# A change to a kernel

A Trainium2 kernel in raw Bass. Each change is traced through the code before it is run; then its result is given, and at the end why.

## The inputs

From the reference program:

~~~python
kernel_name = 'mk_conv_preact_d2_conv_nhwc768_r4_8ce5f4'
~~~

The reference program's inputs, by name, type and shape:

~~~text
x: float32 [1, 16, 16, 192]
L0_conv_w_qkv: float32 [576, 192]
L0_conv_b_qkv: float32 [576]
L0_conv_w_pool_q: float32 [3, 3, 1, 16]
L0_conv_w_pool_k: float32 [3, 3, 1, 16]
L0_conv_w_pool_v: float32 [3, 3, 1, 16]
L0_conv_g_q: float32 [16]
L0_conv_b_q: float32 [16]
L0_conv_g_k: float32 [16]
L0_conv_b_k: float32 [16]
L0_conv_g_v: float32 [16]
L0_conv_b_v: float32 [16]
L0_conv_rel_pos_h: float32 [127, 16]
L0_conv_rel_pos_w: float32 [127, 16]
L0_conv_w_proj: float32 [192, 192]
L0_conv_b_proj: float32 [192]
L1_conv_qkv_w: float32 [192, 576]
L1_conv_qkv_b: float32 [576]
L1_conv_FacTu_w: float32 [192, 16]
L1_conv_q_facts_w: float32 [16, 16]
L1_conv_v_facts_w: float32 [16, 16]
L1_conv_FacTv_w: float32 [16, 192]
L1_conv_rel_pos_h: float32 [95, 16]
L1_conv_rel_pos_w: float32 [95, 16]
L1_conv_proj_w: float32 [192, 192]
L1_conv_proj_b: float32 [192]
~~~

## The kernel

This version passes the check below. Parts that the changes do not touch are left out, as marked.

~~~python
from contextlib import ExitStack
import concourse.bass as bass
from concourse import mybir
F32 = mybir.dt.float32
F32R = mybir.dt.float32r
ALU = mybir.AluOpType
ACT = mybir.ActivationFunctionType
AXX = mybir.AxisListType.X
SIDE = 16
TOK = SIDE * SIDE
DIM = 192
HEADS = 12
HD = DIM // HEADS
HALF = DIM // 2
GROUP = 6
QT = TOK // 128
HG = HEADS // 4
PAIRS = HEADS // 2
PARITY = (slice(0, 64), slice(64, 128))
REL = 2 * SIDE - 1
PADDED = SIDE + 2
TAPS = 9
EPS = 1e-5
D_SPLIT = 5
A, B, D, C, E = range(5)
PARTS = {
# ... lines 27 to 32 left out
ROWS = {A: 128, B: 128, D: 128, C: 128, E: 64}
ID0, CEN0, AVG0, SUM0 = 0, 128, 256, 384
NCST = SUM0 + 128
# ... lines 36 to 38 left out
MASK = 63
GRP0 = 65
NVEC = GRP0 + HALF
def q_place(h):
    return (A, h) if h < 8 else (D, h - 8)
def k_place(h):
    return (B, h) if h < 8 else (D, h - 4)
def attention_blocks(nc, x_t, w_qkv0, w_qkv1, consts, hots, vectors, neg_hot, rel, lora, biases, v_bias1, w_proj, w_proj_q, out_t):
    with ExitStack() as ctx:
        def sb(name, shape, dt=F32):
            return ctx.enter_context(nc.sbuf_tensor(name, shape, dt))
        def sem(name):
            return ctx.enter_context(nc.semaphore(name))
        def sems(name):
            return [sem(f"{name}_{b}") for b in range(2)]
# ... lines 54 to 62 left out
        w0 = sb("w0", [HALF, 2, 3 * DIM])
        w1 = sb("w1", [HALF, 2, 3 * DIM])
        cst = sb("cst", [128, NCST])
        vec = sb("vec", [128, NVEC])
# ... lines 67 to 78 left out
        wpq = sb("wpq", [128, 2, DIM])
        taps_m = sb("taps_m", [128, 2, TAPS, 128])
        pick = sb("pick", [128, 4, 8, 64], F32R)
        warm = sb("warm", [128, 128], mybir.dt.bfloat16)
# ... lines 83 to 97 left out
        mx = sb("mx", [128, HG, QT, 66], F32R)
        mt = sb("mt", [128, HG, TOK], F32R)
        pt = sb("pt", [128, HEADS, QT, TOK])
        ones = sb("ones", [128, TOK])
        va = sb("va", [128, QT, HEADS, 32])
        os_ = sb("os_", [128, HG, TOK])
        slog = sb("slog", [128, HG, TOK])
        srec = sb("srec", [128, HG, TOK])
        on = sb("on", [128, HG, TOK])
        bank = [ctx.enter_context(nc.psum_tensor(f"bank{i}", [128, 512], F32)) for i in range(8)]
        ring = [bank[1], bank[4], bank[6], bank[0]]
        key_banks = [bank[2], bank[3], bank[2], bank[3]] * 2 + [bank[2], bank[3], bank[4], bank[0]]
        pick_banks = {(0, 0): (bank[6], bank[0]), (0, 2): (bank[5], bank[5]), (1, 0): (bank[6], bank[0])}
        mt_ps = bank[2][0:66, 0:TOK]
        y_ps = [bank[7][0:HALF, 0:TOK], bank[6][0:HALF, 0:TOK]]
        o_ps = [bank[5][:, 0:TOK], bank[5][:, 0:TOK], bank[1][:, 0:TOK]]
        sum_ps = [bank[5][:, 0:TOK], bank[5][:, 0:TOK], bank[3][:, 0:TOK]]
        qkv_ps = [bank[i][:, 0:TOK] for i in range(5)]
        qkv1_ps = [bank[i][:, 0:TOK] for i in (0, 3, 5)]
        cen_ps = {t: bank[i][:, 0:TOK] for t, i in ((A, 0), (B, 5), (D, 5), (C, 7), (E, 7))}
        var_ps = {t: bank[i][:, c:c + TOK] for t, i, c in ((A, 1, 0), (B, 1, 0), (D, 3, 0), (C, 7, TOK), (E, 7, TOK))}
        turn_ps, group_ps, v_ps = {C: bank[7], E: bank[7]}, bank[4][0:HALF], bank[7]
        ident = cst[:, ID0:ID0 + 128]
        centre = cst[:, CEN0:CEN0 + 128]
        average = cst[:, AVG0:AVG0 + 128]
        group_avg = vec[0:HALF, GRP0:GRP0 + HALF]
        sum_sel = cst[:, SUM0:SUM0 + 128]
        d_x, d_w0, d_cst, d_vec, d_w1 = map(sem, ("d_x", "d_w0", "d_cst", "d_vec", "d_w1"))
        d_nhot, d_rel, d_lora, d_vb, d_wp, d_wpq = map(sem, ("d_nhot", "d_rel", "d_lora", "d_vb", "d_wp", "d_wpq"))
        d_hot = sem("d_hot")
        d_bias = sem("d_bias")
        add_set = sem("add_set")
        x_ones = sem("x_ones")
# ... lines 131 to 145 left out
        lora_w = sem("lora_w")
        w1_set = sem("w1_set")
        padded = sem("padded")
        conv_step = [sem("conv_step_k"), sem("conv_step_d")]
# ... lines 150 to 153 left out
        varied = sem("varied")
        logged = sem("logged")
        rstd_set = sem("rstd_set")
        scaled = sem("scaled")
        full_set = sem("full_set")
        v_turned = sem("v_turned")
        gn_stat, gn_mom, gn_in = map(sems, ("gn_stat", "gn_mom", "gn_in"))
        gn_sum, gn_mean, gn_msq, gn_var, gn_log, gn_rstd = map(
            sems, ("gn_sum", "gn_mean", "gn_msq", "gn_var", "gn_log", "gn_rstd"))
        xn_set = sems("xn_set")
        projected = sems("projected")
        v_proj = sem("v_proj")
        hi_set, lo_set = sems("hi_set"), sems("lo_set")
        picked = sems("picked")
        moved_q, moved_k = sems("moved_q"), sems("moved_k")
        q_rows = {(b, g): sem(f"q_rows_{b}_{g}") for b, g in ((0, 1), (1, 1), (1, 2))}
        k_rows = {(b, g): sem(f"k_rows_{b}_{g}") for b, g in ((0, 1), (1, 1), (1, 2))}
        rel_done = sems("rel_done")
        rel_h, rel_l = sems("rel_h"), sems("rel_l")
        v_set = sems("v_set")
        scored = sems("scored")
        maxed = sems("maxed")
        max_t = sems("max_t")
        max_c = sems("max_c")
        keyed = sems("keyed")
        exped = sems("exped")
        weighed = sems("weighed")
        o_copied = sems("o_copied")
        summed = sems("summed")
        s_logged, s_rec = sems("s_logged"), sems("s_rec")
        normed = sems("normed")
        y_done = sems("y_done")
        x_set = sem("x_set")
        out_ready = sems("out_ready")
        order0 = [A, B, C, D, E]
        order1 = [A, B, D]
        cen_order = [A, B, D, C, E]
        n_cen = {t: i + 1 for i, t in enumerate(cen_order)}
        place3 = {A: 0, B: 1, D: 2}
        n_padded = {t: i + 1 for i, t in enumerate(order0)}
        def unit_rel_dst(g, r, low):
            return r2[64 * r + 32 * low:64 * r + 32 * low + 32, 2 * g:2 * g + 2, :]
        by_dma = ((0, 1), (1, 1), (1, 2))
        def n_moved(b, g):
            return sum((b, k) not in by_dma for k in range(g + 1))
        def ring_bank(g, n):
            return ring[(6 * g + n) % 4]
        def unit_rel_src(g, r):
            return ring_bank(g, r)[0:32, :].rearrange("p (n j) -> p j n", j=2)
        lora_ps = [bank[i][0:HALF, 0:2 * DIM].rearrange("p (t n) -> p t n", t=2) for i in (3, 5)]
        block = ctx.enter_context(nc.Block())
        @block.sync
        def _(sp):
            sp.dma_start(xs[0][0:HALF], x_t.rearrange("(t p) n -> p t n", p=HALF)).then_inc(d_x, 16)
            sp.dma_start(w0[:, :, 0:2 * DIM], w_qkv0.rearrange("(t p) n -> p t n", p=HALF)[:, :, 0:2 * DIM]).then_inc(d_w0, 16)
            sp.dma_start(w0[:, :, 2 * DIM:], w_qkv0.rearrange("(t p) n -> p t n", p=HALF)[:, :, 2 * DIM:]).then_inc(d_w0, 16)
            sp.dma_start(relt[:], rel).then_inc(d_rel, 16)
            sp.dma_start(w1[:], w_qkv1.rearrange("(t p) n -> p t n", p=HALF)).then_inc(d_w1, 16)
            sp.dma_start(vb1[:], v_bias1).then_inc(d_vb, 16)
            sp.dma_start(add_w[HALF:HALF + 1].rearrange("p b t n -> p (b t n)"), biases).then_inc(d_bias, 16)
            def q_by_dma(b, g):
                sp.wait_ge(lo_set[b], 3 if g == 2 else 1)
                for j in range(2):
                    t, i = q_place(4 * g + 2 * j)
                    for k, part in enumerate((hi, hi, lo, lo)):
                        sp.dma_start(q2[k:128:4, 2 * g + j, :].bitcast(F32),
                                     part[16 * i:16 * i + 32, place3[t], :].bitcast(F32)).then_inc(q_rows[b, g], 16)
            def k_by_dma(b, g):
                sp.wait_ge(lo_set[b], 3 if g == 2 else 2)
                for j in range(2):
                    t, i = k_place(4 * g + 2 * j)
                    for k, part in enumerate((hi, lo, hi, lo)):
                        sp.dma_start(k2[k:128:4, 2 * g + j, :].bitcast(F32),
                                     part[16 * i:16 * i + 32, place3[t], :].bitcast(F32)).then_inc(k_rows[b, g], 16)
            for b, g in by_dma:
                q_by_dma(b, g)
                k_by_dma(b, g)
# ... lines 231 to 235 left out
        def _(pool):
# ... lines 237 to 256 left out
            def windows(b):
                for k in (2 * b, 2 * b + 1):
                    row = relt_s[:, k, 0:1]
                    src = bass.AP(row.tensor, row.offset, [list(row.ap[0]), [1, SIDE], [1, SIDE]])
                    first = 16 * (k % 2)
                    pool.tensor_scalar(rel_w[:, k, :, first:first + 16], src, HD ** 0.5, None, ALU.mult).then_inc(rel_set, 1)
# ... lines 263 to 282 left out
            pool.wait_ge(padded, n_padded[E])
            pool.wait_ge(p_sum, TAPS - D_SPLIT)
            convolve_pool(E, 1, 0, TAPS - D_SPLIT - 1, TAPS - D_SPLIT)
            pool.wait_ge(p_sum, 2 * TAPS - D_SPLIT)
            windows(1)
        @block.scalar
        def _(act):
# ... lines 290 to 296 left out
            def group_rstd(b):
                act.wait_ge(gn_var[b], 1)
                act.activation(glog[:], gvar[:], ACT.Ln).then_inc(gn_log[b], 1)
                act.wait_ge(gn_log[b], 1)
                act.activation(grstd[:], glog[:], ACT.Exp, scale=-0.5).then_inc(gn_rstd[b], 1)
            def tile_stats(t):
                r, n = ROWS[t], n_cen[t]
                act.wait_ge(centred, n)
                act.activation(sq[0:r, t, :], cen_ps[t][0:r], ACT.Square).then_inc(squared, 1)
            def tile_rstd(t):
                r, n = ROWS[t], n_cen[t]
                act.wait_ge(varied, n)
                act.activation(lnl[0:r, t, :], var_ps[t][0:r], ACT.Ln, bias=vec[0:r, MASK + 1:MASK + 2]).then_inc(logged, 1)
                act.wait_ge(logged, n)
                act.activation(rstd[0:r, t, :], lnl[0:r, t, :], ACT.Exp, scale=-0.5).then_inc(rstd_set, 1)
            def move_q(b, g):
                act.wait_ge(picked[b], 2 * n_moved(b, g) - 1)
                act.activation(q2[:, 2 * g:2 * g + 2, :], pick_banks[b, g][0][:, :].rearrange("p (j n) -> p j n", j=2),
                               ACT.Copy).then_inc(moved_q[b], 1)
            def move_k(b, g):
                act.wait_ge(picked[b], 2 * n_moved(b, g))
                act.activation(k2[:, 2 * g:2 * g + 2, :], pick_banks[b, g][1][:, :].rearrange("p (j n) -> p j n", j=2),
                               ACT.Copy).then_inc(moved_k[b], 1)
            def rel_high(b, g, r):
                act.wait_ge(rel_done[b], 2 * g + r + 1)
                act.activation(unit_rel_dst(g, r, 0), unit_rel_src(g, r), ACT.Copy).then_inc(rel_h[b], 1)
            def copy_maxima(b, g):
                act.wait_ge(max_t[b], g + 1)
                if b == 0 and g == 0:
                    act.wait_ge(mx_zeroed, 2)
                act.activation(mt[0:66, g, :], mt_ps, ACT.Copy).then_inc(max_c[b], 1)
            def exponentials(b, h):
                act.wait_ge(keyed[b], h + 1)
                act.activation(pt[:, h, :, :], key_banks[h][:, :].rearrange("p (k n) -> p k n", k=QT),
                               ACT.Exp, scale=HD ** -0.5).then_inc(exped[b], 1)
            def o_copy(b, g):
                act.wait_ge(weighed[b], g + 1)
                act.activation(os_[:, g, :], o_ps[g], ACT.Copy).then_inc(o_copied[b], 1)
            def group_tail(b, g):
                act.wait_ge(summed[b], g + 1)
                act.activation(slog[:, g, :], sum_ps[g], ACT.Ln).then_inc(s_logged[b], 1)
                act.wait_ge(s_logged[b], g + 1)
                act.activation(srec[:, g, :], slog[:, g, :], ACT.Exp, scale=-1.0).then_inc(s_rec[b], 1)
            def first_stage(b, between={}):
                move_q(b, 0)
                if 0 in between:
                    between[0]()
                rel_high(b, 0, 0)
                rel_high(b, 0, 1)
                move_k(b, 0)
            def stage(b, s, between={}):
                g = s - 1
                rel_high(b, s, 0)
                copy_maxima(b, g)
                rel_high(b, s, 1)
                if 0 in between:
                    between[0]()
                exponentials(b, 4 * g)
                exponentials(b, 4 * g + 1)
                if g >= 1:
                    o_copy(b, g - 1)
                if 1 in between:
                    between[1]()
                exponentials(b, 4 * g + 2)
                if 2 in between:
                    between[2]()
                exponentials(b, 4 * g + 3)
                if 3 in between:
                    between[3]()
            def last_stage(b):
                group_tail(b, HG - 3)
                copy_maxima(b, HG - 1)
                o_copy(b, HG - 2)
                if b == 0:
                    tile_rstd(E)
                exponentials(b, 4 * (HG - 1))
                exponentials(b, 4 * (HG - 1) + 1)
                exponentials(b, 4 * (HG - 1) + 2)
                if b == 0:
                    v_to_tokens_e()
                exponentials(b, 4 * (HG - 1) + 3)
                group_tail(b, HG - 2)
                group_tail(b, HG - 1)
            def copy_lora():
                act.wait_ge(lora_t, 1)
                act.activation(lo_t[:], bank[5][0:16, 0:2 * DIM].rearrange("p (k n) -> p k n", k=2), ACT.Copy).then_inc(lora_c, 1)
            def set_picks():
                act.wait_ge(zeroed, 2)
                act.wait_ge(d_cst, 16)
                idv = ident.rearrange("p (i c) -> p i c", i=8)
                for v, copies in ((0, (0, 1)), (1, (2, 3)), (2, (0, 2)), (3, (1, 3))):
                    for k in copies:
                        act.activation(pick[:, v, :, k:64:4], idv, ACT.Copy).then_inc(picks_set, 1)
            def pad_tile(i):
                t = order0[i]
                r = ROWS[t]
                act.wait_ge(projected[0], i + 1)
                act.wait_ge(d_vec, 16)
                act.activation(pad[0:r, t, 1:1 + SIDE, 1:1 + SIDE],
                               qkv_ps[i][0:r].rearrange("p (a c) -> p a c", a=SIDE), ACT.Identity,
                               bias=vec[0:r, BQKV0 + t:BQKV0 + t + 1]).then_inc(padded, 1)
            def v_tap_matrices(first, last):
                for k in range(first, last):
                    act.activation(taps_m[:, 1, k, :], centre, ACT.Copy,
                                   scale=vec[:, TAP0 + 9 * C + k:TAP0 + 9 * C + k + 1]).then_inc(vtaps_set, 1)
            def high(t):
                act.wait_ge(full_set, n_cen[t])
                act.activation(hi[:, place3[t], :], full[:, t, :], ACT.Copy).then_inc(hi_set[0], 1)
            def v_to_tokens_e():
                act.wait_ge(v_turned, 2)
                act.wait_ge(ones_set, 1)
                act.activation(va[:, :, 8:12, 0:HD],
                               turn_ps[E][:, 0:QT * HD * 4].rearrange("p (q h c) -> p q h c", q=QT, c=HD), ACT.Copy).then_inc(v_set[0], 1)
# ... lines 410 to 414 left out
            v_tap_matrices(0, 5)
            tile_stats(A)
            v_tap_matrices(5, 7)
            tile_rstd(A)
            v_tap_matrices(7, TAPS)
            copy_lora()
            pad_tile(2)
            pad_tile(3)
            high(A)
            tile_stats(B)
            pad_tile(4)
            tile_rstd(B)
            first_stage(0, {0: lambda: high(B)})
            tile_stats(D)
            def d_and_c():
                high(D)
                tile_stats(C)
            stage(0, 1, {0: lambda: tile_rstd(D), 1: d_and_c, 2: lambda: move_q(0, 2)})
            stage(0, 2, {0: lambda: tile_rstd(C), 3: lambda: tile_stats(E)})
            last_stage(0)
            for t in range(2):
                act.wait_ge(gn_stat[1], t + 1)
                act.activation(xs[1][0:HALF, t, :], y_ps[t], ACT.Copy).then_inc(x_set, 1)
            group_rstd(1)
            def high1(t):
                i = order1.index(t)
                act.wait_ge(projected[1], i + 1)
                act.activation(hi[:, place3[t], :], qkv1_ps[i], ACT.Identity,
                               bias=vec[:, BQKV1 + place3[t]:BQKV1 + place3[t] + 1]).then_inc(hi_set[1], 1)
            high1(A)
            high1(B)
            first_stage(1)
            high1(D)
            stage(1, 1)
            stage(1, 2)
            last_stage(1)
            act.wait_ge(y_done[1], 2)
            act.activation(xs[2][0:HALF, 1, :], y_ps[1], ACT.Copy).then_inc(out_ready[1], 1)
        @block.vector
        def _(dve):
            def stream(b, t):
                return xs[0][0:HALF, t, :] if b == 0 else y_ps[t]
            def group_norm_in(b):
                if b == 0:
                    dve.wait_ge(d_x, 16)
                for t in range(2):
                    if b == 1:
                        dve.wait_ge(y_done[0], t + 1)
                    dve.bn_stats(stats[:, t, :], stream(b, t)).then_inc(gn_stat[b], 1)
                for t in range(2):
                    dve.wait_ge(gn_stat[b], t + 1)
                    dve.bn_aggr(mom[:, t, :], stats[:, t, :]).then_inc(gn_mom[b], 1)
                dve.wait_ge(gn_mom[b], 2)
                dve.tensor_tensor(sums[:], mom[:, :, 0], mom[:, :, 0], ALU.mult).then_inc(gn_in[b], 1)
            def group_norm_out(b):
# ... lines 470 to 477 left out
                for t in range(2):
                    if b == 1:
                        dve.wait_ge(x_set, t + 1)
                    dve.tensor_scalar(xn[:, t, :], stream(b, t), gmean[:, t:t + 1], grstd[:, t:t + 1],
                                      ALU.subtract, ALU.mult).then_inc(xn_set[b], 1)
            def normalise(t):
                r, n = ROWS[t], n_cen[t]
                dve.wait_ge(rstd_set, n)
                dve.tensor_tensor(nrm[0:r, t, :], cen_ps[t][0:r], rstd[0:r, t, :], ALU.mult).then_inc(scaled, 1)
                dve.wait_ge(scaled, n)
                dve.tensor_scalar(full[0:r, t, :], nrm[0:r, t, :], vec[0:r, LNG0 + t:LNG0 + t + 1],
                                  vec[0:r, LNB0 + t:LNB0 + t + 1], ALU.mult, ALU.add).then_inc(full_set, 1)
            def move_k(b, g):
                dve.wait_ge(picked[b], 2 * n_moved(b, g))
                dve.tensor_copy(k2[:, 2 * g:2 * g + 2, :], pick_banks[b, g][1][:, :].rearrange("p (j n) -> p j n", j=2)).then_inc(moved_k[b], 1)
            def rel_low(b, g, r):
                dve.wait_ge(rel_h[b], 2 * g + r + 1)
                dve.tensor_tensor(unit_rel_dst(g, r, 1), unit_rel_src(g, r), unit_rel_dst(g, r, 0).bitcast(F32),
                                  ALU.subtract).then_inc(rel_l[b], 1)
            def maximum(b, h):
                dve.wait_ge(scored[b], h + 1)
                if b == 0 and h == 0:
                    dve.wait_ge(mx_zeroed, 1)
                dve.tensor_reduce(mx[:, h // 4, :, 64 * (h % 2) + h % 4 // 2], ring_bank(h // 4, 2 + h % 4)[:, :].rearrange("p (q n) -> p q n", q=QT),
                                  AXX, ALU.max).then_inc(maxed[b], 1)
            def o_norm(b, g):
                dve.wait_ge(s_rec[b], g + 1)
                if g == HG - 1:
                    dve.wait_ge(weighed[b], g + 1)
                dve.tensor_tensor(on[:, g, :], o_ps[g] if g == HG - 1 else os_[:, g, :], srec[:, g, :],
                                  ALU.mult).then_inc(normed[b], 1)
            def stage(b, s, between={}):
                rel_low(b, s, 0)
                rel_low(b, s, 1)
                if 0 in between:
                    between[0]()
                maximum(b, 4 * s)
                maximum(b, 4 * s + 1)
                if 1 in between:
                    between[1]()
                maximum(b, 4 * s + 2)
                maximum(b, 4 * s + 3)
# ... lines 520 to 524 left out
            dve.wait_ge(d_vec, 16)
            for k in range(TAPS):
                dve.tensor_scalar(taps_m[:, 0, k, :], centre, vec[:, TAP0 + 9 * A + k:TAP0 + 9 * A + k + 1], None,
                                  ALU.mult).then_inc(qtaps_set, 1)
# ... lines 529 to 536 left out
            def taps(t, first, last):
                s = (B, D).index(t)
                dst = conv[:, s, :].rearrange("p (a c) -> p a c", a=SIDE)
                for k in range(first, last):
                    src = pad[:, t, k // 3:k // 3 + SIDE, k % 3:k % 3 + SIDE]
                    w = vec[:, TAP0 + 9 * t + k:TAP0 + 9 * t + k + 1]
                    if k == 0:
                        dve.wait_ge(padded, n_padded[t])
                        dve.tensor_scalar(dst, src, w, None, ALU.mult).then_inc(conv_step[s], 1)
                    else:
                        dve.wait_ge(conv_step[s], k)
                        dve.scalar_tensor_tensor(out=dst, in0=src, scalar=w, in1=dst, op0=ALU.mult,
                                                 op1=ALU.add).then_inc(conv_step[s], 1)
            def add_lora(k):
                dve.wait_ge(d_w1, 16)
                dve.wait_ge(lora_w, k + 1)
                for_w = w1[:, :, 2 * DIM * k:2 * DIM * k + DIM]
                dve.tensor_tensor(for_w, lora_ps[k], for_w, ALU.add).then_inc(w1_set, 1)
            def low(t):
                i = place3[t]
                dve.wait_ge(hi_set[0], i + 1)
                dve.tensor_tensor(lo[:, i, :], full[:, t, :], hi[:, i, :].bitcast(F32), ALU.subtract).then_inc(lo_set[0], 1)
            taps(B, 0, TAPS)
            normalise(A)
            dve.wait_ge(d_nhot, 16)
            dve.tensor_copy(ident_r[:], ident).then_inc(id_set, 1)
# ... lines 563 to 565 left out
            def k_in():
                normalise(B)
                low(B)
            def v_to_tokens():
                dve.wait_ge(ones_set, 1)
                dve.wait_ge(v_turned, 1)
                dve.tensor_copy(va[:, :, 0:8, 0:HD],
                                turn_ps[C][:, 0:QT * HD * 8].rearrange("p (q h c) -> p q h c", q=QT, c=HD)).then_inc(v_set[0], 1)
            k_in()
            stage(0, 0, {0: lambda: taps(D, 3, D_SPLIT)})
            add_lora(0)
            stage(0, 1, {0: lambda: normalise(D), 1: lambda: low(D)})
            move_k(0, 2)
            stage(0, 2, {0: lambda: normalise(C), 1: v_to_tokens})
            normalise(E)
            o_norm(0, HG - 3)
            o_norm(0, HG - 2)
            o_norm(0, HG - 1)
            group_norm_in(1)
            group_norm_out(1)
            add_lora(1)
            def low1(t):
                i = order1.index(t)
                dve.wait_ge(hi_set[1], i + 1)
                dve.scalar_tensor_tensor(out=lo[:, place3[t], :], in0=qkv1_ps[i],
                                         scalar=vec[:, BQKV1 + place3[t]:BQKV1 + place3[t] + 1],
                                         in1=hi[:, place3[t], :].bitcast(F32), op0=ALU.add, op1=ALU.subtract).then_inc(lo_set[1], 1)
            def v_in():
                dve.wait_ge(d_vb, 16)
                dve.wait_ge(v_proj, 1)
                for q in range(QT):
                    dve.tensor_tensor(va[:, q, :, 0:HD],
                                      v_ps[:, q * DIM:(q + 1) * DIM].rearrange("p (h c) -> p h c", h=HEADS),
                                      vb1[:].rearrange("p (h c) -> p h c", h=HEADS), ALU.add).then_inc(v_set[1], 1)
            low1(A)
            low1(B)
            stage(1, 0, {0: lambda: low1(D)})
            v_in()
            stage(1, 1)
            stage(1, 2)
            o_norm(1, HG - 3)
            o_norm(1, HG - 2)
            o_norm(1, HG - 1)
            dve.wait_ge(y_done[1], 1)
            dve.tensor_copy(xs[2][0:HALF, 0, :], y_ps[0]).then_inc(out_ready[0], 1)
        @block.tensor
        def _(pe):
            warm_row = warm[:, 0:1]
            warm_again = bass.AP(warm_row.tensor, warm_row.offset, [list(warm_row.ap[0]), [0, 4], [1, 128]])
            def warm_up(n, to=bank[6]):
                for _ in range(n):
                    pe.matmul(to[:, :], warm[:], warm_again, start=True, stop=True)
            def group_sums(b):
                pe.wait_ge(gn_in[b], 1)
                if b == 0:
                    pe.wait_ge(d_vec, 16)
                pe.matmul(group_ps[:, 0:4], group_avg, mom[:].rearrange("p t k -> p (t k)"), start=True, stop=False)
                pe.matmul(group_ps[:, 1:4:2], group_avg, sums[:], start=False, stop=True).then_inc(gn_sum[b], 1)
            def project(b, i, t, w):
                for n, (p, col, width) in enumerate(PARTS[t]):
                    for k in range(2):
                        if i == 0:
                            pe.wait_ge(xn_set[b], k + 1)
                            if b == 1:
                                pe.wait_ge(w1_set, 1)
                        mm = pe.matmul((qkv_ps if b == 0 else qkv1_ps)[i][p:p + width, :], w[:, k, col:col + width], xn[:, k, :],
                                       start=(k == 0), stop=(k == 1))
                mm.then_inc(projected[b], 1)
            def convolve(t, v, first, last):
                r = ROWS[t]
                if first == 0:
                    pe.wait_ge(padded, order0.index(t) + 1)
                for k in range(first, last):
                    pe.wait_ge(vtaps_set if v else qtaps_set, k + 1)
                    mm = pe.matmul(cen_ps[t][0:r, :], taps_m[:, v, k, 0:r],
                                   pad[:, t, k // 3:k // 3 + SIDE, k % 3:k % 3 + SIDE],
                                   start=(k == 0), stop=(k == TAPS - 1))
                    if k == TAPS - 1:
                        mm.then_inc(centred, 1)
            def variance(t):
                r = ROWS[t]
                pe.wait_ge(squared, n_cen[t])
                if t == D:
                    pe.wait_ge(w1_set, 1)
                pe.matmul(var_ps[t][0:r, :], average[0:r, 0:r], sq[0:r, t, :], start=True, stop=True).then_inc(varied, 1)
            def centre_tile(t):
                r = ROWS[t]
                if t == B:
                    pe.wait_ge(conv_step[0], TAPS)
                    pe.wait_ge(lora_c, 1)
                    parts = [conv[:, 0, :]]
                elif t == D:
                    pe.wait_ge(full_set, n_cen[B])
                    pe.wait_ge(conv_step[1], D_SPLIT)
                    pe.wait_ge(p_sum, TAPS - D_SPLIT)
                    parts = [conv[:, 1, :], conv_p[:, 0, :]]
                else:
                    pe.wait_ge(p_sum, 2 * TAPS - D_SPLIT)
                    pe.wait_ge(v_set[0], 1)
                    parts = [conv_p[0:64, 1, :]]
                for n, part in enumerate(parts):
                    mm = pe.matmul(cen_ps[t][0:r], centre[0:r, 0:r], part, start=(n == 0), stop=(n == len(parts) - 1))
                mm.then_inc(centred, 1)
            def turn(t):
                r = ROWS[t]
                pe.wait_ge(full_set, n_cen[t])
                for q in range(QT):
                    mm = pe.transpose(turn_ps[t][:, q * r:(q + 1) * r], full[0:r, t, q * 128:(q + 1) * 128],
                                      ident[0:r, 0:r])
                mm.then_inc(v_turned, 1)
            def ring_free(b, g, n):
                if n < 4:
                    g, n = g - 1, n + 2
                else:
                    n -= 4
                if g < 0:
                    if n >= 4:
                        pe.wait_ge((moved_q, moved_k)[n - 4][b], 1)
                elif n < 2:
                    pe.wait_ge(rel_l[b], 2 * g + n + 1)
                else:
                    pe.wait_ge(maxed[b], 4 * g + n - 1)
            def pick_unit(b, g, n):
                place, v = ((q_place, 0), (k_place, 2))[n]
                if g in (0, 2):
                    pe.wait_ge(lo_set[b], 3 if g == 2 else n + 1)
                    pe.wait_ge(picks_set, 8)
                if g == 2:
                    if n == 0:
                        pe.wait_ge(full_set, n_cen[D])
                    else:
                        pe.wait_ge(moved_q[b], 2)
                for j in range(2):
                    t, i = place(4 * g + 2 * j)
                    dst = pick_banks[b, g][n][:, j * TOK:(j + 1) * TOK]
                    pe.matmul(dst, pick[:, v, i:i + 2, :], hi[:, place3[t], :], start=True, stop=False)
                    mm = pe.matmul(dst, pick[:, v + 1, i:i + 2, :], lo[:, place3[t], :], start=False, stop=True)
                mm.then_inc(picked[b], 1)
            def rel_units(b, g):
                if (b, g) in by_dma:
                    pe.wait_ge(q_rows[b, g], 8 * 16)
                else:
                    pe.wait_ge(moved_q[b], n_moved(b, g))
                if g == 0:
                    pe.wait_ge(rel_set, 2 * b + 2)
                ring_free(b, g, 0)
                ring_free(b, g, 1)
                if b == 0 and g == 0:
                    pe.wait_ge(padded, 5)
                heads = [q2[rows, 2 * g:2 * g + 2, :].rearrange("p j (y x) -> p y x j", x=SIDE) for rows in PARITY]
# ... lines 716 to 726 left out
            def score_pair(b, g, j):
                pair = 2 * g + j
                if j == 0:
                    pe.wait_ge(rel_l[b], 2 * g + 2)
                    if (b, g) in by_dma:
                        pe.wait_ge(k_rows[b, g], 8 * 16)
                    else:
                        pe.wait_ge(moved_k[b], n_moved(b, g))
                    pe.wait_ge(d_hot, 16)
                ring_free(b, g, 2 + 2 * j)
                ring_free(b, g, 3 + 2 * j)
                for q in range(QT):
                    cols = slice(q * 128, q * 128 + 128)
                    for part in range(2):
                        for r, rows in enumerate(PARITY):
                            mm = pe.matmul(ring_bank(g, 2 + 2 * j + r)[:, q * TOK:(q + 1) * TOK], (q2, r2)[part][rows, pair, cols],
                                           hot2[rows, :] if part else k2[rows, pair, :], start=(part == 0), stop=(part == 1))
                            if q == QT - 1 and part == 1:
                                mm.then_inc(scored[b], 1)
            def turn_maxima(b, g):
                pe.wait_ge(maxed[b], 4 * g + 4)
                if b == 0 and g == 0:
                    pe.wait_ge(id_set, 2)
                if g >= 1:
                    pe.wait_ge(exped[b], 4 * g - 1)
                for q in range(QT):
                    mm = pe.matmul(mt_ps[:, q * 128:(q + 1) * 128], mx[:, g, q, :], ident_r[:],
                                   start=True, stop=True)
                mm.then_inc(max_t[b], 1)
            def pair_by_key(b, g, j):
                pair, h = 2 * g + j, 4 * g + 2 * j
                if j == 0:
                    pe.wait_ge(max_c[b], g + 1)
                if b == 0 and h == 0:
                    pe.wait_ge(logged, n_cen[D])
                if h >= 1 and (g, j) != (HG - 1, 1):
                    pe.wait_ge(exped[b], h)
                for k in range(QT):
                    cols = slice(k * 128, k * 128 + 128)
                    for part in range(3):
                        for r, rows in enumerate(PARITY):
                            weights = (k2[rows, pair, cols], hot2[rows, cols], nhot_r[rows, j, :])[part]
                            moving = (q2[rows, pair, :], r2[rows, pair, :], mt[rows, g, :])[part]
                            mm = pe.matmul(key_banks[h + r][:, k * TOK:(k + 1) * TOK], weights, moving,
                                           start=(part == 0), stop=(part == 2))
                            if k == QT - 1 and part == 2:
                                mm.then_inc(keyed[b], 1)
            def weigh(b, g):
                pe.wait_ge(exped[b], 4 * g + 4)
                pe.wait_ge(v_set[b], 1 if b == 0 and g < HG - 1 else 2)
                if b == 1 and g == 0:
                    pe.wait_ge(lo_set[1], 3)
                if g == 1:
                    pe.wait_ge(s_logged[b], 1)
                for k in range(QT):
                    for j in range(4):
                        mm = pe.matmul(o_ps[g][32 * j:32 * j + 32, :], va[:, k, 4 * g + j, :], pt[:, 4 * g + j, k, :],
                                       start=(k == 0), stop=(k == QT - 1), skip_group_check=True)
                mm.then_inc(weighed[b], 1)
            def spread_sums(b, g):
                pe.wait_ge(o_copied[b], g + 1)
                pe.matmul(sum_ps[g], sum_sel, os_[:, g, :], start=True, stop=True).then_inc(summed[b], 1)
            first_y = [[True, True], [True, True]]
            def onto_y(b, t, weights, moving, stop=False):
                mm = pe.matmul(y_ps[t], weights, moving, start=first_y[b][t], stop=stop, skip_group_check=True)
                first_y[b][t] = False
                return mm
            def out_project(b, g, t):
                pe.wait_ge(normed[b], g + 1)
                pe.wait_ge(d_wp, 16)
                mm = onto_y(b, t, wp[:, b, g, t * HALF:(t + 1) * HALF], on[:, g, :], stop=(g == HG - 1))
                if g == HG - 1:
                    mm.then_inc(y_done[b], 1)
            def q_project(t):
                pe.wait_ge(d_wpq, 16)
                if t == 0:
                    pe.wait_ge(v_set[0], 2)
                for k, (tile, r) in enumerate(((A, 128), (D, 64))):
                    onto_y(0, t, wpq[0:r, k, t * HALF:(t + 1) * HALF], full[0:r, tile, :])
            def direct_sums(b, g):
                pe.wait_ge(exped[b], 4 * g + 4)
                pe.wait_ge(zeroed, 3)
                for k in range(QT):
                    for j in range(4):
                        mm = pe.matmul(sum_ps[g][32 * j:32 * j + 32, :], ones[:, 0:32], pt[:, 4 * g + j, k, :],
                                       start=(k == 0), stop=(k == QT - 1), skip_group_check=True)
                mm.then_inc(summed[b], 1)
            def first_stage(b, between={}):
                pick_unit(b, 0, 0)
                if 0 in between:
                    between[0]()
                rel_units(b, 0)
                pick_unit(b, 0, 1)
                if 1 in between:
                    between[1]()
                score_pair(b, 0, 0)
                score_pair(b, 0, 1)
                if 2 in between:
                    between[2]()
            def stage(b, s, between={}):
                g = s - 1
                rel_units(b, s)
                if 0 in between:
                    between[0]()
                turn_maxima(b, g)
                if 1 in between:
                    between[1]()
                pair_by_key(b, g, 0)
                if 2 in between:
                    between[2]()
                score_pair(b, s, 0)
                score_pair(b, s, 1)
                if 3 in between:
                    between[3]()
                pair_by_key(b, g, 1)
                if 4 in between:
                    between[4]()
                if g >= 1:
                    spread_sums(b, g - 1)
                if 5 in between:
                    between[5]()
            def add_input(b, t):
                if b == 0:
                    pe.wait_ge(add_set, 1)
                    pe.wait_ge(d_bias, 16)
                    pe.wait_ge(x_ones, 2)
                    if t == 0:
                        pe.wait_ge(v_set[0], 2)
                else:
                    pe.wait_ge(x_set, 2)
                    pe.wait_ge(v_set[1], 2)
                if t == 1:
                    pe.wait_ge(maxed[b], 4 * (HG - 1) + 1)
                onto_y(b, t, add_w[:, b, t, :], xs[b][:, t, :])
            def last_stage(b):
                g = HG - 1
                add_input(b, 1)
                turn_maxima(b, g)
                weigh(b, g - 1)
                if b == 0:
                    variance(E)
                pair_by_key(b, g, 0)
                if b == 0:
                    q_project(1)
                pair_by_key(b, g, 1)
                spread_sums(b, g - 1)
                if b == 0:
                    turn(E)
                out_project(b, 0, 1)
                if b == 0:
                    q_project(0)
                    add_input(0, 0)
                out_project(b, 0, 0)
                direct_sums(b, g)
                weigh(b, g)
                out_project(b, 1, 0)
                out_project(b, 1, 1)
                out_project(b, 2, 0)
                out_project(b, 2, 1)
            def lora_first():
                pe.wait_ge(d_lora, 16)
                for k in range(2):
                    mm = pe.matmul(bank[5][0:16, k * DIM:(k + 1) * DIM], lo_w[:, 2 * DIM + 16 * k:2 * DIM + 16 * k + 16],
                                   lo_w[:, 0:DIM], start=True, stop=True)
                mm.then_inc(lora_t, 1)
            def lora_second(k):
                pe.wait_ge(lora_c, 1)
                if k == 0:
                    pe.wait_ge(padded, n_padded[D])
                for t in range(2):
                    mm = pe.matmul(lora_ps[k][:, t, :], lo_t[:, k, t * HALF:(t + 1) * HALF], lo_w[:, DIM:2 * DIM],
                                   start=True, stop=True)
                mm.then_inc(lora_w, 1)
            pe.wait_ge(warm_set, 1)
            warm_up(8)
            group_sums(0)
            warm_up(5)
            pe.wait_ge(d_w0, 32)
            project(0, 0, A, w0)
            project(0, 1, B, w0)
            convolve(A, 0, 0, TAPS)
            lora_first()
            variance(A)
            project(0, 2, C, w0)
            project(0, 3, D, w0)
            centre_tile(B)
            project(0, 4, E, w0)
            variance(B)
            def c_first():
                convolve(C, 1, 2, 4)
                lora_second(0)
            first_stage(0, {0: lambda: convolve(C, 1, 0, 2), 1: c_first, 2: lambda: centre_tile(D)})
            stage(0, 1, {0: lambda: variance(D), 1: lambda: convolve(C, 1, 4, 6), 3: lambda: convolve(C, 1, 6, TAPS), 4: lambda: pick_unit(0, 2, 0), 5: lambda: pick_unit(0, 2, 1)})
            stage(0, 2, {1: lambda: variance(C), 2: lambda: turn(C), 3: lambda: weigh(0, 0), 5: lambda: centre_tile(E)})
            last_stage(0)
            warm_up(5, bank[2])
            group_sums(1)
            lora_second(1)
            warm_up(3, bank[2])
            project(1, 0, A, w1)
            project(1, 1, B, w1)
            def project_rest():
                pe.wait_ge(w1_set, 2)
                project(1, 2, D, w1)
                warm_up(1, bank[2])
            def project_v(q):
                pe.wait_ge(w1_set, 2)
                for k in range(2):
                    mm = pe.matmul(v_ps[:, q * DIM:(q + 1) * DIM], xn[:, k, q * 128:(q + 1) * 128],
                                   w1[:, k, 2 * DIM:3 * DIM], start=(k == 0), stop=(k == 1))
                if q == 1:
                    mm.then_inc(v_proj, 1)
            project_v(0)
            first_stage(1, {0: lambda: project_v(1), 1: project_rest, 2: lambda: warm_up(3, bank[2])})
            stage(1, 1, {1: lambda: add_input(1, 0)})
            stage(1, 2, {1: lambda: weigh(1, 0)})
            last_stage(1)
def shape_constants(np):
    cst = np.zeros((128, NCST), np.float32)
    r = np.arange(128)
    same = (r[:, None] // HD == r[None, :] // HD).astype(np.float32) / HD
    cst[:, ID0:ID0 + 128] = np.eye(128, dtype=np.float32)
    cst[:, CEN0:CEN0 + 128] = np.eye(128, dtype=np.float32) - same
    cst[:, AVG0:AVG0 + 128] = same
    c = np.arange(HALF)
    vec = np.zeros((128, NVEC), np.float32)
    vec[:HALF, GRP0:GRP0 + HALF] = (c[:, None] // GROUP == c[None, :] // GROUP) / np.float32(GROUP)
    cst[:, SUM0:SUM0 + 128] = r[:, None] == r[None, :] // 32 * 32 + HD
    t = np.arange(TOK)
    hots = np.zeros((128, TOK), np.float32)
    for k in range(SIDE):
        for first in range(0, 128, 32):
            hots[first + k] = t // SIDE == k
            hots[first + SIDE + k] = t % SIDE == k
    hot = np.zeros((128, 2, 128), np.float32)
    for j in range(2):
        hot[j, j] = hot[64 + j, j] = -1.0
    return cst, hots, hot.reshape(128, 256), vec
def kernel(**inputs):
# ... lines 966 to 971 left out
    for t, parts in PARTS.items():
        for n, (p, col, width) in enumerate(parts):
            name = "qk"[n] if t == D else kind[t]
            rep = width // HD
            taps = a[f"L0_conv_w_pool_{name}"].reshape(TAPS, HD)
            vec[p:p + width, TAP0 + 9 * t:TAP0 + 9 * t + TAPS] = np.tile(taps.T, (rep, 1))
            vec[p:p + width, BQKV0 + t] = a["L0_conv_b_qkv"][col:col + width]
            vec[p:p + width, LNG0 + t] = np.tile(a[f"L0_conv_g_{name}"], rep)
            vec[p:p + width, LNB0 + t] = np.tile(a[f"L0_conv_b_{name}"], rep)
# ... lines 981 to 985 left out
    for k, name in enumerate(("L0_conv_rel_pos_h", "L0_conv_rel_pos_w", "L1_conv_rel_pos_h", "L1_conv_rel_pos_w")):
        rel[:, k] = np.tile(np.repeat(a[name][REL - 1::-1].T, 4, axis=0), (2, 1))
# ... lines 988 to 1006 left out
    args = [nc.dram_tensor(k, v.shape, F32, kind="ExternalInput").ap() for k, v in arrays.items()]
    out = nc.dram_tensor("out_t", (DIM, TOK), F32, kind="ExternalOutput").ap()
# ... lines 1009 to 1013 left out
~~~

## The check

Each version is built for the chip and then run in the instruction-level simulator with its race detector on. The run must end, and the outputs must be finite and agree with the reference within bounds. A version can fail by a data race, a semaphore race, a deadlock, NaN or inf, wrong values, a read of memory that it has not written, or a refusal by the build. The simulator fills memory that was never written with NaN and refuses most reads of bytes that still belong to an earlier tile.

## Change 1, to the kernel above

~~~diff
--- before.py
+++ after.py
@@ -107,15 +107,16 @@
         bank = [ctx.enter_context(nc.psum_tensor(f"bank{i}", [128, 512], F32)) for i in range(8)]
         ring = [bank[1], bank[4], bank[6], bank[0]]
         key_banks = [bank[2], bank[3], bank[2], bank[3]] * 2 + [bank[2], bank[3], bank[4], bank[0]]
-        pick_banks = {(0, 0): (bank[6], bank[0]), (0, 2): (bank[5], bank[5]), (1, 0): (bank[6], bank[0])}
+        pick_banks = {(0, 0): (bank[6], bank[0]), (0, 2): (bank[5], bank[5]),
+                      (1, 0): (bank[6], bank[0]), (1, 1): (bank[5], bank[3]), (1, 2): (bank[5], bank[5])}
         mt_ps = bank[2][0:66, 0:TOK]
         y_ps = [bank[7][0:HALF, 0:TOK], bank[6][0:HALF, 0:TOK]]
-        o_ps = [bank[5][:, 0:TOK], bank[5][:, 0:TOK], bank[1][:, 0:TOK]]
-        sum_ps = [bank[5][:, 0:TOK], bank[5][:, 0:TOK], bank[3][:, 0:TOK]]
+        o_ps = [bank[i][:, 0:TOK] for i in (5, 1, 5)]
+        sum_ps = [bank[i][:, 0:TOK] for i in (5, 1, 3)]
         qkv_ps = [bank[i][:, 0:TOK] for i in range(5)]
-        qkv1_ps = [bank[i][:, 0:TOK] for i in (0, 3, 5)]
+        qkv1_ps = [bank[i][:, 0:TOK] for i in (0, 3, 2)]
         cen_ps = {t: bank[i][:, 0:TOK] for t, i in ((A, 0), (B, 5), (D, 5), (C, 7), (E, 7))}
-        var_ps = {t: bank[i][:, c:c + TOK] for t, i, c in ((A, 1, 0), (B, 1, 0), (D, 3, 0), (C, 7, TOK), (E, 7, TOK))}
+        var_ps = {t: bank[i][:, c:c + TOK] for t, i, c in ((A, 1, 0), (B, 1, 0), (D, 5, TOK), (C, 7, TOK), (E, 7, TOK))}
         turn_ps, group_ps, v_ps = {C: bank[7], E: bank[7]}, bank[4][0:HALF], bank[7]
         ident = cst[:, ID0:ID0 + 128]
         centre = cst[:, CEN0:CEN0 + 128]
@@ -166,8 +167,8 @@
         hi_set, lo_set = sems("hi_set"), sems("lo_set")
         picked = sems("picked")
         moved_q, moved_k = sems("moved_q"), sems("moved_k")
-        q_rows = {(b, g): sem(f"q_rows_{b}_{g}") for b, g in ((0, 1), (1, 1), (1, 2))}
-        k_rows = {(b, g): sem(f"k_rows_{b}_{g}") for b, g in ((0, 1), (1, 1), (1, 2))}
+        q_rows = {(0, 1): sem("q_rows_0_1")}
+        k_rows = {(0, 1): sem("k_rows_0_1")}
         rel_done = sems("rel_done")
         rel_h, rel_l = sems("rel_h"), sems("rel_l")
         v_set = sems("v_set")
@@ -193,7 +194,7 @@
         n_padded = {t: i + 1 for i, t in enumerate(order0)}
         def unit_rel_dst(g, r, low):
             return r2[64 * r + 32 * low:64 * r + 32 * low + 32, 2 * g:2 * g + 2, :]
-        by_dma = ((0, 1), (1, 1), (1, 2))
+        by_dma = ((0, 1),)
         def n_moved(b, g):
             return sum((b, k) not in by_dma for k in range(g + 1))
         def ring_bank(g, n):
@@ -429,8 +430,8 @@
             def d_and_c():
                 high(D)
                 tile_stats(C)
-            stage(0, 1, {0: lambda: tile_rstd(D), 1: d_and_c, 2: lambda: move_q(0, 2)})
-            stage(0, 2, {0: lambda: tile_rstd(C), 3: lambda: tile_stats(E)})
+            stage(0, 1, {0: lambda: tile_rstd(D), 1: d_and_c, 2: lambda: move_q(0, 2), 3: lambda: tile_rstd(C)})
+            stage(0, 2, {3: lambda: tile_stats(E)})
             last_stage(0)
             for t in range(2):
                 act.wait_ge(gn_stat[1], t + 1)
@@ -444,8 +445,10 @@
             high1(A)
             high1(B)
             first_stage(1)
+            move_q(1, 1)
+            move_k(1, 1)
             high1(D)
-            stage(1, 1)
+            stage(1, 1, {0: lambda: move_q(1, 2)})
             stage(1, 2)
             last_stage(1)
             act.wait_ge(y_done[1], 2)
@@ -575,8 +578,9 @@
             stage(0, 0, {0: lambda: taps(D, 3, D_SPLIT)})
             add_lora(0)
             stage(0, 1, {0: lambda: normalise(D), 1: lambda: low(D)})
+            normalise(C)
             move_k(0, 2)
-            stage(0, 2, {0: lambda: normalise(C), 1: v_to_tokens})
+            stage(0, 2, {0: v_to_tokens})
             normalise(E)
             o_norm(0, HG - 3)
             o_norm(0, HG - 2)
@@ -599,9 +603,11 @@
                                       vb1[:].rearrange("p (h c) -> p h c", h=HEADS), ALU.add).then_inc(v_set[1], 1)
             low1(A)
             low1(B)
-            stage(1, 0, {0: lambda: low1(D)})
+            stage(1, 0)
+            low1(D)
             v_in()
             stage(1, 1)
+            move_k(1, 2)
             stage(1, 2)
             o_norm(1, HG - 3)
             o_norm(1, HG - 2)
@@ -645,8 +651,6 @@
             def variance(t):
                 r = ROWS[t]
                 pe.wait_ge(squared, n_cen[t])
-                if t == D:
-                    pe.wait_ge(w1_set, 1)
                 pe.matmul(var_ps[t][0:r, :], average[0:r, 0:r], sq[0:r, t, :], start=True, stop=True).then_inc(varied, 1)
             def centre_tile(t):
                 r = ROWS[t]
@@ -687,14 +691,16 @@
                     pe.wait_ge(maxed[b], 4 * g + n - 1)
             def pick_unit(b, g, n):
                 place, v = ((q_place, 0), (k_place, 2))[n]
-                if g in (0, 2):
+                if g != 1:
                     pe.wait_ge(lo_set[b], 3 if g == 2 else n + 1)
                     pe.wait_ge(picks_set, 8)
                 if g == 2:
-                    if n == 0:
+                    if b == 0:
                         pe.wait_ge(full_set, n_cen[D])
-                    else:
+                    if b == 1 and n == 0:
                         pe.wait_ge(moved_q[b], 2)
+                    if n == 1:
+                        pe.wait_ge(moved_q[b], n_moved(b, g))
                 for j in range(2):
                     t, i = place(4 * g + 2 * j)
                     dst = pick_banks[b, g][n][:, j * TOK:(j + 1) * TOK]
@@ -747,6 +753,9 @@
                 pe.wait_ge(maxed[b], 4 * g + 4)
                 if b == 0 and g == 0:
                     pe.wait_ge(id_set, 2)
+                if b == 1 and g == 0:
+                    pe.wait_ge(lo_set[1], 3)
+                    pe.wait_ge(moved_k[1], 2)
                 if g >= 1:
                     pe.wait_ge(exped[b], 4 * g - 1)
                 for q in range(QT):
@@ -758,7 +767,7 @@
                 if j == 0:
                     pe.wait_ge(max_c[b], g + 1)
                 if b == 0 and h == 0:
-                    pe.wait_ge(logged, n_cen[D])
+                    pe.wait_ge(w1_set, 1)
                 if h >= 1 and (g, j) != (HG - 1, 1):
                     pe.wait_ge(exped[b], h)
                 for k in range(QT):
@@ -774,9 +783,9 @@
             def weigh(b, g):
                 pe.wait_ge(exped[b], 4 * g + 4)
                 pe.wait_ge(v_set[b], 1 if b == 0 and g < HG - 1 else 2)
-                if b == 1 and g == 0:
-                    pe.wait_ge(lo_set[1], 3)
-                if g == 1:
+                if g == 0:
+                    pe.wait_ge(moved_k[b], n_moved(b, HG - 1))
+                if g == HG - 1:
                     pe.wait_ge(s_logged[b], 1)
                 for k in range(QT):
                     for j in range(4):
@@ -915,9 +924,12 @@
             def c_first():
                 convolve(C, 1, 2, 4)
                 lora_second(0)
+            def q_and_c():
+                pick_unit(0, 2, 0)
+                variance(C)
             first_stage(0, {0: lambda: convolve(C, 1, 0, 2), 1: c_first, 2: lambda: centre_tile(D)})
-            stage(0, 1, {0: lambda: variance(D), 1: lambda: convolve(C, 1, 4, 6), 3: lambda: convolve(C, 1, 6, TAPS), 4: lambda: pick_unit(0, 2, 0), 5: lambda: pick_unit(0, 2, 1)})
-            stage(0, 2, {1: lambda: variance(C), 2: lambda: turn(C), 3: lambda: weigh(0, 0), 5: lambda: centre_tile(E)})
+            stage(0, 1, {0: lambda: variance(D), 1: lambda: convolve(C, 1, 4, 6), 3: lambda: convolve(C, 1, 6, TAPS), 4: q_and_c, 5: lambda: pick_unit(0, 2, 1)})
+            stage(0, 2, {2: lambda: turn(C), 3: lambda: weigh(0, 0), 5: lambda: centre_tile(E)})
             last_stage(0)
             warm_up(5, bank[2])
             group_sums(1)
@@ -925,10 +937,6 @@
             warm_up(3, bank[2])
             project(1, 0, A, w1)
             project(1, 1, B, w1)
-            def project_rest():
-                pe.wait_ge(w1_set, 2)
-                project(1, 2, D, w1)
-                warm_up(1, bank[2])
             def project_v(q):
                 pe.wait_ge(w1_set, 2)
                 for k in range(2):
@@ -937,8 +945,16 @@
                 if q == 1:
                     mm.then_inc(v_proj, 1)
             project_v(0)
-            first_stage(1, {0: lambda: project_v(1), 1: project_rest, 2: lambda: warm_up(3, bank[2])})
-            stage(1, 1, {1: lambda: add_input(1, 0)})
+            def second_picks():
+                pick_unit(1, 1, 0)
+                pick_unit(1, 1, 1)
+            def last_q():
+                pick_unit(1, 2, 0)
+            def last_k():
+                pick_unit(1, 2, 1)
+                add_input(1, 0)
+            first_stage(1, {0: lambda: project_v(1), 1: second_picks, 2: lambda: project(1, 2, D, w1)})
+            stage(1, 1, {1: last_q, 4: last_k})
             stage(1, 2, {1: lambda: weigh(1, 0)})
             last_stage(1)
 def shape_constants(np):
~~~

### Trace

**Step 1. Hunks in order.**
- `pick_banks` gains (1,1) on banks 5 and 3, and (1,2) on bank 5. `o_ps` becomes banks 5,1,5 and `sum_ps` 5,1,3. `qkv1_ps[2]` moves to bank 2, and `var_ps[D]` to bank 5, columns 256 to 511.
- `q_rows`, `k_rows` and `by_dma` keep only (0,1).
- ACT: `tile_rstd(C)` moves to the end of stage(0,1). `move_q(1,1)`, `move_k(1,1)` and `move_q(1,2)` are added.
- DVE: `normalise(C)` moves before `move_k(0,2)`, and `v_to_tokens` before maxima 8 and 9. `low1(D)` follows stage(1,0). `move_k(1,2)` is added.
- PE: `variance(D)` loses its `w1_set` wait. Waits change in `pick_unit`, `turn_maxima`, `pair_by_key` and `weigh`. `variance(C)` moves to slot 4 of stage(0,1). Block 1 gets new picks and a later D projection; some warm-ups go.

**Step 2. D's variance in bank 5.** Can it meet another user of that bank? `centre_tile(D)` waits for `full_set >= 2`, so B's reads are over. `variance(D)` waits for `squared >= 3`, so ACT's Square of D has completed. Its start flag clears written-bits of the bank, but D's centre group is already finished and data stays. ACT reads the variance, then DVE reads the centred tile after `rstd_set`. The next bank 5 write is `pick_unit(0,2,0)`, behind `full_set >= 3`. Both reads precede that.

**Step 3. Bank 3 in block 0.** The former wait on `logged` is gone from `pair_by_key(0,0,0)`. What remains in bank 3 is `lora_ps[0]`, read by `add_lora(0)`; `pe.wait_ge(w1_set, 1)` covers it. The older `qkv_ps[3]` read is covered by `padded` 4 in `lora_second(0)`. DVE issues `add_lora(0)` before stage(0,1), and its producer `lora_second(0)` is earlier on PE, so no cycle forms.

**Step 4. Can C's earlier variance deadlock?** PE runs convolve C up to tap 8, `pair_by_key(0,0,1)`, `pick_unit(0,2,0)`, `variance(C)`, `pick_unit(0,2,1)`. ACT runs exp 0, exp 1, `high(D)`, `tile_stats(C)`, exp 2, `move_q(0,2)`, exp 3, `tile_rstd(C)`. The first pick needs `lo_set` 3, which DVE gives after maxima 4,5 and `high(D)`. `squared` 4 comes before exp 2; `move_q(0,2)` needs `picked` 3, already issued. The second pick needs `moved_q` 2. `tile_rstd(C)` needs `varied` 4. DVE then does `normalise(C)` and `move_k(0,2)` at `picked` 4. Counts stay in order A,B,D,C, and every chain points backward.

**Step 5. Does `v_to_tokens` before maximum 8 block PE?** It needs `v_turned` 1. PE reaches `turn(C)` after `rel_units(0,2)`, `turn_maxima(0,1)` (`maxed` 8, `exped` 3) and `pair_by_key(0,1,0)` (`exped` 4). None of these needs maximum 8. `turn(C)` overwrites bank 7 behind `full_set` 4, after the C reads. `score_pair(0,2,*)` needs `maxed` up to 8 and `rel_l` 6, both earlier on DVE. No cycle.

**Step 6. Output banks.** `weigh(b,1)` now writes bank 1 with no `s_logged` wait. The last ring use there is `ring_bank(2,4)`, (12+4)%4=0, head 10. The preceding `turn_maxima(b,2)` waits for `maxed` 12. `spread_sums(b,1)` reuses bank 1 after `o_copied` 2.
`weigh(b,2)` writes bank 5, where `group_tail(b,0)` read the sums; the `g == HG - 1` wait on `s_logged` 1 closes that. For `weigh(b,0)`, bank 5 held picks: `moved_k` must reach 2 in block 0 and 3 in block 1.

**Step 7. Crossing to block 1.** `rel_units(1,0)` writes bank 1, and `ring_free` gives no wait for it. Is the Ln of `sum_ps[1]` over? `out_project(0,1,*)` waited for `normed` 2, which needs `s_rec` 2 and thus `s_logged` 2. `lora_second(1)` writes bank 5 after `out_project(0,2,*)` waited for `normed` 3, which follows the bank 5 read in `o_norm`. Both are ordered.

**Step 8. New picks (1,1).** With g=1 `pick_unit` has no waits of its own. Data: q heads 4,6 are (A,4),(A,6) and k is (B,4),(B,6); PE already waited for `lo_set[1]` 2 in `pick_unit(1,0,1)`, and low follows high. Slices reach index 8 of 8. Bank 5 held `lora_ps[1]`; `project_v(0)` waited for `w1_set` 2. Bank 3 held `qkv1_ps[1]`; `lo_set` 2 means both readers finished.
The pick patterns hi,hi,lo,lo and hi,lo,hi,lo equal the removed DMA order, so the rows match. `picked[1]` reaches 3 and 4, exactly what `move_q(1,1)` and `move_k(1,1)` await, with `n_moved(1,1)` = 2. Old q2 and k2 readers are earlier PE work, ordered through `picked`.

**Step 9. D projection in bank 2.** It follows the block 0 exponentials (`exped` 12 was awaited) and PE's own warm-ups. The removed `w1_set` 2 wait was already met in `project_v(0)`. ACT reads it in `high1(D)` and DVE in `low1(D)`. The next write, `turn_maxima(1,0)`, waits for `lo_set[1]` 3. Its `moved_k[1]` 2 wait also frees bank 3 before `pair_by_key(1,0,0)`. DVE reaches `low1(D)` after maxima 0 to 3, all scored before the projection. ACT's two new moves depend only on earlier picks.

**Step 10. Picks (1,2).** `last_q` overwrites bank 5 after `moved_q` 2. ACT's `move_q(1,2)` awaits `picked` 5, after `copy_maxima(1,0)`, whose `turn_maxima` precedes `last_q`. `last_k` needs `moved_q` 3; ACT gives that before exp 0, so nothing circles. DVE's `move_k(1,2)` awaits `picked` 6 and follows maxima 4 to 7, which the scores before `last_k` feed. `add_input(1,0)` needs `v_set[1]` 2, given before DVE's stage(1,1). `rel_units(1,2)` finds `moved_q` 3.

**Step 11. Could mixed increments meet a wait wrongly?** `moved_k[1]` gets 1 and 2 from ACT, 3 from DVE. DVE's needs `picked` 6, whose PE instruction comes after PE's wait for 2. In block 0, `picked` 4 likewise follows PE's wait for 1. Fixed order.

**Step 12. Legality and unseen lines.** PSUM is read by ACT and DVE only, written by matmul, and each output is at most 256 columns within one bank. Matmul outputs stay fp32. Semaphores decrease in number. Unseen parts of `rel_units`, `group_norm_out`, `convolve_pool` and `kernel` are not touched by the diff.

**Step 13. Weighing.** No fault was found. The riskiest new access is `weigh(b,1)` in bank 1 and its reuse by `rel_units(1,0)`; `pe.wait_ge(maxed[b], 4 * g + 4)` and the `normed` chain close these. The forecast is a pass.

Verdict before the run: it passes the check (chance of passing: 88 in 100).

### Result

The version passed the check. It also gave the right result on a Trainium2 chip.

## Why change 1 passed

A near version failed with a data race:

~~~text
PsumBankConflict: PSUM bank conflict (core 0): PE WRITE(bank5) and the earlier Activation READ(bank5) both use PSUM bank 5, partitions 0-31, and nothing orders them: the earlier instruction is Activation instruction #68 and engine PE is only synchronized with Activation instructions through #66.
Prior Instruction I-288 : ACT Activation wait:S[summed_0]>=1 out=[dt.float32@slog_set:[[768, 128], [1, 256]]] in=[dt.float32@bank5_set+256:[[512, 128], [1, 256]], 0, 1, 0] func=ActivationFunctionType.Ln  update:S[s_logged_0]++1
[cut]
~~~

From that version to this one (the hunks that bear on the fault; 3 others are left out):

~~~diff
--- before.py
+++ after.py
@@ -112,6 +112,6 @@
         mt_ps = bank[2][0:66, 0:TOK]
         y_ps = [bank[7][0:HALF, 0:TOK], bank[6][0:HALF, 0:TOK]]
-        o_ps = [bank[5][:, 0:TOK], bank[5][:, 0:TOK], bank[1][:, 0:TOK]]
-        sum_ps = [bank[5][:, TOK:2 * TOK], bank[5][:, TOK:2 * TOK], bank[3][:, 0:TOK]]
+        o_ps = [bank[i][:, 0:TOK] for i in (5, 1, 5)]
+        sum_ps = [bank[i][:, 0:TOK] for i in (5, 1, 3)]
         qkv_ps = [bank[i][:, 0:TOK] for i in range(5)]
         qkv1_ps = [bank[i][:, 0:TOK] for i in (0, 3, 2)]
@@ -785,6 +786,6 @@
                 if g == 0:
                     pe.wait_ge(moved_k[b], n_moved(b, HG - 1))
-                if g == 1:
-                    pe.wait_ge(o_copied[b], 1)
+                if g == HG - 1:
+                    pe.wait_ge(s_logged[b], 1)
                 for k in range(QT):
                     for j in range(4):
@@ -794,6 +795,4 @@
             def spread_sums(b, g):
                 pe.wait_ge(o_copied[b], g + 1)
-                if g == 1:
-                    pe.wait_ge(s_logged[b], 1)
                 pe.matmul(sum_ps[g], sum_sel, os_[:, g, :], start=True, stop=True).then_inc(summed[b], 1)
             first_y = [[True, True], [True, True]]
~~~

Bank 5 is the tight place. `spread_sums(b, 0)` puts the group 0 sums there and ACT's `group_tail(b, 0)` reads them with Ln, while PE soon has more output groups to write.

In the near version `o_ps[1]` was `bank[5][:, 0:TOK]` and `sum_ps[0]` was the other half of the same bank. `weigh(b, 1)` waited for `o_copied[b]` at 1, which covers the copy of the outputs but not the later Ln. The `s_logged` wait stood in `spread_sums(b, 1)`, which PE issues after `weigh(b, 1)`. The message shows this: the Ln on `bank5_set+256` is Activation #68 and PE is synchronized only through #66. The writer is likely `weigh(0, 1)`, since the message prints no PE instruction.

Here `o_ps[1]` is bank 1. Its last ring reader, maximum 10, is covered by `pe.wait_ge(maxed[b], 4 * g + 4)` in `turn_maxima(b, 2)`. The next output write to bank 5 is `weigh(b, 2)`, and `if g == HG - 1: pe.wait_ge(s_logged[b], 1)` puts it after the Ln. The deciding rule, in the message and in the Trainium skill's PSUM page, is that two engines need ordering per bank and partition quadrant, so disjoint columns do not help. The chip run gave the right result.

The trace in hindsight. The forecast was right. Step 6 decided it: it moved `weigh(b,1)` to bank 1 behind `maxed` 12 and closed bank 5 with `s_logged` 1 before `weigh(b,2)`. Step 7 closed the crossing into block 1 through `normed` 2 and 3.

Step 12 is false in "each output is at most 256 columns": `warm_up` writes `to[:, :]`, which is 512 columns and fills one bank.

The passing check settles for the simulator the deadlock questions of steps 4, 5 and 10. The unseen part of `rel_units` was set aside in step 12, though step 7 relied on its write to bank 1.

To carry over. When outputs and sums are moved among PSUM banks, list every reader of the whole bank, the other column half included, and check that the wait for the last one stands before the first new write in PE's issue order, not in a later step.
